# A change to a kernel

A Trainium2 kernel in raw Bass. Each change is traced through the code before it is run; then its result is given, and at the end why.

## The inputs

The reference program's inputs, by name, type and shape:

~~~text
x: float32 [8, 512, 256]
cond_256: float32 [8, 64]
cond_64: float32 [8, 64]
L0_cond_input_basis: float32 [64, 256]
L0_cond_mode_to_rank: float32 [64, 64]
L0_cond_output_basis: float32 [64, 256]
L0_ffn_router_w: float32 [256, 8]
L0_ffn_w1: float32 [8, 256, 512]
L0_ffn_w2: float32 [8, 512, 256]
L1_cond_q_right: float32 [4, 64]
L1_cond_spectral_gate: float32 [1, 1, 1, 64]
L1_ffn_wqkv: float32 [2, 256, 1536]
L1_ffn_q_scale: float32 [2, 64]
L1_ffn_k_scale: float32 [2, 64]
L1_ffn_wo: float32 [2, 512, 256]
L1_ffn_ln_g: float32 [2, 256]
L1_ffn_ln_b: float32 [2, 256]
L1_ffn_w1: float32 [2, 256, 1364]
L1_ffn_b1: float32 [2, 1364]
L1_ffn_w2: float32 [2, 682, 256]
L1_ffn_b2: float32 [2, 256]
~~~

## The kernel

This version passes the check below. Parts that the changes do not touch are left out, as marked.

~~~python
from contextlib import ExitStack
import concourse.bass as bass
from concourse import mybir
from concourse.alu_op_type import AluOpType as ALU
import numpy as np
F32 = mybir.dt.float32
BF16 = mybir.dt.bfloat16
U32 = mybir.dt.uint32
ACT = mybir.ActivationFunctionType
AX = mybir.AxisListType
P = 128
B, T, D = 8, 512, 256
DC = D // P
NW = T // P
K = 64
Q = 32
E, F = 8, 512
FC = F // P
TOP = 2
G = TOP * NW
TILES = TOP * B * T // P + E
PAIRS = TILES // 2
CH = B * NW
MW = K + E
N_MADE = 19
L = 2
H, DH = 8, 64
INNER = H * DH
IC = INNER // P
HID = D * 4 * 2 // 3
HJ = [P] * ((HID - P // 2) // P) + [(HID - P // 2) % P, P // 2]
NJ = len(HJ)
AT = [sum(HJ[:j]) for j in range(NJ)]
FULL = NJ - 2
GATE_AT = [HID + HJ[-1] + AT[j] for j in range(NJ - 1)] + [HID]
MASKED = -1.0e30
LN_EPS = 1e-5
NORM_FLOOR = 1e-24
LN_SHIFT = 2.0 ** 20
class Counter:
    def __init__(self, start=None):
        self.n = dict(start or {})
    def take(self, name, k):
        v = self.n.get(name, 0)
        self.n[name] = v + k
        return v
def window_start(s, l, w):
    return [dict(kind=kind, s=s, l=l, w=w) for kind in ("qkv", "rope", "square_sum", "norm", "turn")]
ORDERS = [line.split() for line in """
    score:0 qkv rope square_sum norm score:1 turn_p:0 turn_p:1 turn turn_p:2 turn_p:3 rr pv:0 turn_r pv:1 fin
    score:0 qkv score:1 rope square_sum turn_p:0 norm turn_p:1 rr turn_p:2 turn turn_p:3 turn_r pv:0 pv:1 fin
    score:0 qkv rope square_sum score:1 turn_p:0 turn_p:1 norm rr turn_p:2 turn_p:3 turn turn_r pv:0 pv:1 fin
    score:0 qkv rope square_sum turn_p:0 turn_p:1 norm score:1 pv:0 rr turn turn_p:2 turn_p:3 turn_r pv:1 fin
""".strip().split("\n")]
def attention_steps(s, l, after, before=None):
    out = []
    for w in range(NW):
        following = window_start(s, l, w + 1) if w + 1 < NW else window_start(*after, 0) if after else []
        following = {x["kind"]: x for x in following}
        for name in ORDERS[w]:
            kind, _, g = name.rstrip("'").partition(":")
            if kind in ("qkv", "rope", "square_sum", "norm", "turn"):
                if kind in following:
                    out.append(following[kind])
                continue
            at_ = (s, l, w)
            if name.endswith("'"):
                at_ = (s, l, w - 1) if w else before and (*before, NW - 1)
            if at_:
                out.append(dict(kind=kind, s=at_[0], l=at_[1], w=at_[2], **(dict(g=int(g)) if g else {})))
    if after is None:
        for name in ORDERS[0]:
            if name.endswith("'"):
                kind, _, g = name.rstrip("'").partition(":")
                out.append(dict(kind=kind, s=s, l=l, w=NW - 1, **(dict(g=int(g)) if g else {})))
    return out
def ffn_steps(s, l, t0=0, n=T):
    def st(kind, **kw):
        return dict(kind=kind, s=s, l=l, t0=t0, n=n, **kw)
    out = [st("wo", c=c) for c in range(DC)] + [st("mean"), st("var"), st("hnorm")]
    out += [st("gate", j=j) for j in range(NJ)] + [st("gelu")]
    out += [st("value", j=j) for j in range(NJ - 1)] + [st("down", c=c) for c in range(DC)]
    return out
def load_steps(s):
    return [dict(kind="load", s=s), dict(kind="rotate", s=s)]
def pick_steps(s):
    return [dict(kind="pick", s=s)]
def lead_steps(w):
    return [dict(kind="lead", s=0, w=w), dict(kind="lead_rot", s=0, w=w)]
def out_steps(s, wins=range(NW)):
    return [dict(kind="out", s=s, wins=list(wins))]
FFN_AT = [3, 6, 9, 14, 14, 20, 20, 21, 23, 23, 23, 27, 27, 27, 31, 31, 31, 37, 37]
TAIL_AT = [4, 25, 33]
LAST_AT = FFN_AT + [33] + [44] * 20
LOAD_AT = [32, 33, 37]
VECTOR_LATER = dict()
SCALAR_LATER = dict()
def own_order(steps, later):
    at = sorted(range(len(steps)),
                key=lambda n: (n + (0 if steps[n].get("fixed") else later.get(steps[n]["kind"], 0)), n))
    return [steps[n] for n in at]
def place(attention, other, where):
    out, j = [], 0
    upto = before_next(attention)
    for i, x in enumerate(attention):
        while j < len(other) and min(where[j], upto) <= i:
            out.append(other[j])
            j += 1
        out.append(x)
    return out + other[j:]
def before_next(attention):
    found = [i for i, x in enumerate(attention) if x["kind"] == "qkv" and x["w"] == 0]
    return found[-1] if found else len(attention)
def head_of(g, hh):
    return 4 * (g // 2) + g % 2 + 2 * hh
USES = dict(qkv=3, turn=2, turn_r=1, wo=1, mean=1, var=1, gate=1, value=1, down=1, load=DC, rotate=DC, lead=1, lead_rot=1, out=NW)
def number(steps, c):
    out = []
    for st in steps:
        st = dict(st)
        kind, s = st["kind"], st["s"]
        st["use"] = c.take("use", len(st["wins"]) if kind == "out" else USES.get(kind, 0))
        if kind in ("qkv", "rope", "square_sum", "norm", "turn", "turn_r", "rr", "fin"):
            st["win"] = c.take("win_" + kind, 1)
        if kind in ("score", "turn_p", "pv"):
            st["grp"] = c.take("grp_" + kind, 2 if kind in ("score", "pv") else 1)
            st["win"] = st["grp"] // 4
        if kind == "wo":
            st["win"] = c.n["grp_pv"] // 4
            if st["c"] == 0:
                c.n["last_wo_first"] = st["use"]
            st["wo_first"] = c.n["last_wo_first"]
        st["ffn"] = c.take("ffn", kind == "down" and st["c"] == DC - 1)
        st["load"] = c.take("load", kind == "load" or kind == "lead" and st["w"] == NW - 1)
        st["pick"] = c.take("pick", kind == "pick")
        st["outs"] = c.take("outs", kind == "out" and st["wins"][-1] == NW - 1)
        for what in ("qkv", "turn", "turn_r", "wo", "gate", "value", "load", "lead"):
            st[what + "_use"] = c.n.get("last_" + what)
        st["x_use"] = c.n.get(f"last_x{s}")
        if kind in USES:
            c.n["last_" + kind] = c.n["use"] - 1
        if kind in ("rotate", "lead_rot", "down"):
            c.n[f"last_x{s}"] = c.n["last_" + kind]
        out.append(st)
    return out
def schedule():
    def section(att, after, before, other, where):
        return place(attention_steps(*att, after, before), other, where)
    c = Counter()
    head = pick_steps(0) + lead_steps(0) + window_start(0, 0, 0)
    for x in reversed(lead_steps(1) + lead_steps(2) + lead_steps(3)):
        head.insert(4, x)
    head = [dict(x, fixed=True) for x in head]
    first = head + section((0, 0), (1, 0), None, pick_steps(1) + load_steps(1), LOAD_AT)
    first = number([dict(x, each=True) if x["kind"] == "qkv" and (x["s"], x["l"]) == (0, 0) else x for x in first], c)
    start = dict(c.n)
    ffn_at, tail_at = FFN_AT, TAIL_AT
    def front(picks):
        return (section((1, 0), (0, 1), (0, 0), ffn_steps(0, 0), ffn_at)
                + section((0, 1), (1, 1), (1, 0), picks + ffn_steps(1, 0), [0] * len(picks) + ffn_at))
    third = section((1, 1), (0, 0), (0, 1), ffn_steps(0, 1) + out_steps(0) + load_steps(0), ffn_at + tail_at)
    fourth = section((0, 0), (1, 0), (1, 1), pick_steps(1) + ffn_steps(1, 1) + out_steps(1) + load_steps(1),
                     [0] + ffn_at + tail_at)
    body = number(front(pick_steps(0)) + third + fourth, c)
    per = {k: c.n[k] - start.get(k, 0) for k in c.n if not k.startswith("last_")}
    for what in ("qkv", "turn", "turn_r"):
        assert c.n["last_" + what] - start["last_" + what] == per["use"], what
    last = number(front([]) + section((1, 1), None, (0, 1), ffn_steps(0, 1) + out_steps(0) + ffn_steps(1, 1, 0, T // 2)
                                           + out_steps(1, range(NW // 2)), LAST_AT)
                  + ffn_steps(1, 1, T // 2, T // 2) + out_steps(1, range(NW // 2, NW)), Counter(start))
    return first, body, last, per
def build(nc, x, cond_256, cond_64, L0_cond_input_basis, L0_cond_mode_to_rank, L0_cond_output_basis,
# ... lines 173 to 176 left out
    NP = 3
    USE, WIN, GRP, FFN, OUTS = per["use"], per["win_qkv"], per["grp_pv"], per["ffn"], per["outs"]
    LOADS = per["load"]
    assert per["pick"] == LOADS
    assert USE % NP == 0 and WIN % 4 == 0 and GRP % 4 == 0
    ITER = B // 2
    hid_d = nc.dram_tensor("hid_rows", [P * CH, K], F32, kind="Internal").ap()
    w1p_d = nc.dram_tensor("w1_folded", [E * K, F], F32, kind="Internal").ap()
    slots_y = nc.dram_tensor("slots_y", [TILES * P, D], F32, kind="Internal").ap()
    SY = slots_y.rearrange("(u a p) d -> u p a d", p=P, a=2)
    x1 = nc.dram_tensor("x_after_moe", [B, P, NW, D], F32, kind="Internal").ap()
    with ExitStack() as whole:
        def scope(stack):
            return (lambda name, shape, dt=F32: stack.enter_context(nc.sbuf_tensor(name, shape, dt)),
                    lambda name, shape, dt=F32: stack.enter_context(nc.psum_tensor(name, shape, dt)),
                    lambda name: stack.enter_context(nc.semaphore(name)))
        sb, _, sem = scope(whole)
        ident = sb("ident", [P, P])
# ... lines 195 to 200 left out
        wo = sb("wo", [P, L, IC, D])
# ... lines 202 to 217 left out
        XROW = x.rearrange("b (w p) d -> b p w d", p=P)
        experts = ExitStack()
        sb_e = lambda name, shape, dt=F32: experts.enter_context(nc.sbuf_tensor(name, shape, dt))
# ... lines 221 to 225 left out
        with ExitStack() as st:
# ... lines 227 to 241 left out
            EQ = sb("EQ", [Q, Q])
            GQ = sb("GQ", [Q, Q])
            HQ = sb("HQ", [Q, Q])
            EHQ = sb("EHQ", [K, Q])
# ... lines 246 to 248 left out
            UT = sb("UT", [K, K])
# ... lines 250 to 258 left out
            gate = sb("gate", [P, 1])
# ... lines 260 to 288 left out
            Z = parts[0][0][0:K, :].rearrange("p (a j n) -> p a j n", a=2, n=MW)
            M = parts[0][1].rearrange("p (j n) -> p j n", n=MW)
# ... lines 291 to 367 left out
            N_SMALL = 8
            N_LATE = 16
            PREP_QN = 5
            PER = 5 * Q - 2
# ... lines 372 to 374 left out
            N_POOL = 28
            ROUND = 1.5 * 2.0 ** 23
            with nc.Block() as block:
# ... lines 378 to 380 left out
                    def small_load(dst, src, what=small_in):
                        sp.dma_start(dst, src, allow_slow_non_contiguous=True).then_inc(what, 16)
                        n[what is small_late] += 1
                    def load_x(b):
                        sp.dma_start(xin[b % 3][:, :, :], XROW[b]).then_inc(x_in[b % 3], 16)
# ... lines 386 to 397 left out
                    def load_w1(e):
                        sp.dma_start(w1m[:, e, :, :], L0_ffn_w1[e].rearrange("(c p) f -> p c f", p=P)
                                     ).then_inc(expert_w1, 16)
# ... lines 401 to 446 left out
                def _(pool):
# ... lines 448 to 475 left out
                    def pool_step(ins):
                        n[0] += 1
                        ins.then_inc(p_prep, 1)
                        pool.wait_ge(p_prep, n[0])
# ... lines 480 to 492 left out
                    QN = n[0]
# ... lines 494 to 502 left out
                    W_, X_, Y_, Z_ = 0, 1, 2, 3
# ... lines 504 to 550 left out
                    def done(mm):
                        n[0] += 1
                        mm.then_inc(pe_prep, 1)
# ... lines 554 to 561 left out
                    def turn_x(b, c):
                        pe.wait_ge(x_in[b % 3], 16 * (b // 3) + 16)
                        if b >= 2:
                            pe.wait_ge(x_copied, DC * (b - 2) + c + 1)
                        for w in range(NW):
                            mm = pe.transpose(turn_bank[b % 2][c][:, w * P:(w + 1) * P],
                                              xin[b % 3][:, w, c * P:(c + 1) * P], ident[:, :])
                        mm.then_inc(x_full, 1)
                    def proj(b, c):
                        if c == 0:
                            pe.wait_ge(x_copied, DC * b + DC)
                            if b >= 2:
                                pe.wait_ge(projT_done, b - 1)
                        half = slice(b % 2 * K, b % 2 * K + K)
                        mm = pe.matmul(proj_bank[b % 2][half, :], basisT[:, c, :], xT[b % 2][:, c, :],
                                       start=(c == 0), stop=(c == DC - 1))
                        if c == DC - 1:
                            mm.then_inc(proj_full, 1)
                    def fold(e, c):
                        if c == 0:
                            pe.wait_ge(expert_w1, 16 * E)
                            pe.wait_ge(projT_done, B)
                            if e >= 2:
                                pe.wait_ge(w1p_copied, e - 1)
                        mm = pe.matmul(proj_bank[e % 2][0:K, :], outbT[:, c, :], w1m[:, e, c, :],
                                       start=(c == 0), stop=(c == DC - 1))
                        if c == DC - 1:
                            mm.then_inc(w1p_full, 1)
                    def router_product():
                        for c in range(DC):
                            mm = pe.matmul(lnb_b[0:K, K:K + E], outbT[:, c, :], rw[:, c, :],
                                           start=(c == 0), stop=(c == DC - 1))
                        mm.then_inc(lnb_full, 1)
# ... lines 595 to 600 left out
                    def run_beside(n_):
                        for _ in range(n_):
                            do, which, c = beside.pop(0)
                            do(which, c)
# ... lines 605 to 614 left out
                    def shift(l, side, o):
                        for j in range(NJ):
                            col, f = side * NJ + j, (GATE_AT if side else AT)[j]
                            for c in range(DC):
                                mm = pe.matmul(o[0:HJ[j], col:col + 1], w1[:, l, c, f:f + HJ[j]], lnb[:, l, c:c + 1],
                                               start=(c == 0), stop=(c == DC - 1))
                        if side == 1:
                            mm.then_inc(shift_full, 1)
# ... lines 623 to 679 left out
                    def step(ins):
                        n[0] += 1
                        ins.then_inc(v_prep, 1)
                        v.wait_ge(v_prep, n[0])
# ... lines 684 to 764 left out
                    def add_shift(l):
                        v.wait_ge(shift_full, l + 1)
                        pmv = tb[l][:, 0:2 * NJ].rearrange("p (s j) -> p s j", s=2)
                        for j, n_ in ((slice(0, FULL), P),) + tuple((slice(j, j + 1), HJ[j]) for j in range(FULL, NJ)):
                            ins = v.tensor_tensor(b1[0:n_, l, :, j], pmv[0:n_, :, j], b1raw[0:n_, l, :, j], ALU.add)
                        ins.then_inc(shift_taken, 1)
# ... lines 771 to 781 left out
                    def best(of, k, biggest):
                        step(v.tensor_reduce(biggest[:, :], of[:, :, :], AX.X, ALU.max))
                        step(v.tensor_tensor(top[:, :, :], of[:, :, :], biggest[:, :].unsqueeze(2).to_broadcast(by_chunk),
                                             ALU.is_equal))
                        step(v.tensor_tensor(top[:, :, :], top[:, :, :], rev[:, :].unsqueeze(1).to_broadcast(by_chunk),
                                             ALU.mult))
                        step(v.tensor_reduce(first_of[:, :], top[:, :, :], AX.X, ALU.max))
                        return v.tensor_tensor(
                            hits[:, :, k, :, :], top[:, :, :].rearrange("p (b w) e -> p b w e", b=B),
                            first_of[:, :].rearrange("p (b w) -> p b w", b=B).unsqueeze(3).to_broadcast([P, B, NW, E]),
                            ALU.is_equal)
# ... lines 793 to 869 left out
                    def copy_x(b, c):
                        a.wait_ge(x_full, b * DC + c + 1)
                        if b >= 2:
                            a.wait_ge(proj_full, b - 1)
                        a.copy(xT[b % 2][:, c, :], turn_bank[b % 2][c][:, :]).then_inc(x_copied, 1)
                    def copy_proj(b):
                        half = slice(b % 2 * K, b % 2 * K + K)
                        a.wait_ge(proj_full, b + 1)
                        a.copy(projT[half, b // 2, :], proj_bank[b % 2][half, :]).then_inc(projT_done, 1)
# ... lines 879 to 910 left out
        with ExitStack() as st:
            sb, ps, sem = scope(st)
            NB = 6
# ... lines 914 to 933 left out
            def wait_done(eng, s, value):
                if not (isinstance(value, int) and value <= 0):
                    eng.wait_ge(s, value)
            def pairs_walk(eng, one):
                with eng.Fori(0, PAIRS // NB - 1) as i:
                    for k in range(NB):
                        one(i * NB + k, k, i, PAIRS)
                for k in range(NB):
                    one(PAIRS - NB + k, k, PAIRS // NB - 1, NB - k)
# ... lines 943 to 945 left out
                    def fetch(u, k):
                        for par in range(2):
                            row_ = sp.value_load(tile_w1[0:1, bass.ds(u * 2 + par, 1)], min_val=0, max_val=(E - 1) * K)
                            sp.dma_start(w1x[k][par * K:(par + 1) * K, :], w1p_d[bass.ds(row_, K), :]).then_inc(w1_in[k], 16)
# ... lines 950 to 952 left out
                    def one(u, k, i, left):
                        sp.wait_ge(y_copied, u * 2 + 3)
                        sp.dma_start(SY[u], yt[k][:, :, :]).then_inc(y_stored[k], 16)
                        if left > NB:
                            fetch(u + NB, k)
# ... lines 958 to 961 left out
                def _(pool):
                    for u in range(PAIRS):
                        if u >= NB:
                            pool.wait_ge(x_full, u - NB + 1)
                        for par in range(2):
                            t = 2 * u + par
                            pool.indirect_dma_start(
                                out=hx[u % NB][:, par, :], out_offset=None, in_=hid_d,
                                in_offset=bass.IndirectOffsetOnAxis(ap=idx[:, t:t + 1], axis=0)
                            ).then_inc(pair_in[u % NB], 16)
                @block.tensor
                def _(pe):
                    def turn_x(u, k, n):
                        pe.wait_ge(pair_in[k], n * 32 + 32)
                        wait_done(pe, xs_done, u)
                        pe.transpose(xb[:, :], hx[k][:, :, :].rearrange("p a r -> p (a r)"), ident[:, :]).then_inc(x_full, 1)
                    def up(u, k, n):
                        pe.wait_ge(w1_in[k % NB], n * 32 + 32)
                        pe.wait_ge(xs_done, u + 1)
                        for j in range(FC):
                            for par in range(2):
                                half = slice(par * K, par * K + K)
                                mm = pe.matmul(ub[k % 2][par][:, j, :], w1x[k % NB][half, j * P:(j + 1) * P],
                                               xs[k % 2][half, :], start=True, stop=True)
                        mm.then_inc(u_full, 1)
                    def down(u, k):
                        for par in range(2):
                            e = pe.value_load(tile_expert[0:1, bass.ds(u * 2 + par, 1)], min_val=0, max_val=E - 1)
                            pe.wait_ge(h_done, u * 2 + (par + 1))
                            if par == 0:
                                pe.wait_ge(y_copied, u * 2 + 1)
                            for j in range(FC):
                                mm = pe.matmul(yb[par][:, 0:D], hT[k % 2][:, par, j, :],
                                               w2m[:, bass.ds(e, 1), j, :].rearrange("p o d -> p (o d)"),
                                               start=(j == 0), stop=(j == FC - 1))
                            mm.then_inc(y_full, 1)
                    def one(u, k, i, left):
                        if left > 2:
                            turn_x(u + 2, (k + 2) % NB, i + (k + 2) // NB)
                        if left > 1:
                            up(u + 1, k + 1, i + (k + 1) // NB)
                        down(u, k)
# ... lines 1004 to 1013 left out
                    def silu(u, k):
                        for par in range(2):
                            v.wait_ge(tanh_done, u * 2 + (par + 1))
                            v.scalar_tensor_tensor(hT[k % 2][:, par, :, :], tanh[par][:, :, :], 1.0, ub[k % 2][par][:, :, :],
                                                   ALU.add, ALU.mult).then_inc(h_done, 1)
                    def one(u, k, i, left):
                        if left > 1:
                            silu(u + 1, k + 1)
                        v.wait_ge(y_full, u * 2 + 2)
                        v.wait_ge(y_stored[k], i * 16 + 16)
                        v.tensor_copy(yt[k][:, 1, :], yb[1][:, 0:D]).then_inc(y_copied, 1)
# ... lines 1025 to 1029 left out
                    def copy_x(u, k):
                        a.wait_ge(x_full, u + 1)
                        a.copy(xs[k % 2][:, :], xb[:, :]).then_inc(xs_done, 1)
                    def act(u, k):
                        a.wait_ge(u_full, u + 1)
                        for par in range(2):
                            wait_done(a, h_done, u * 2 + (par - 1))
                            a.activation(tanh[par][:, :, :], ub[k % 2][par][:, :, :], ACT.Tanh, scale=0.5
                                         ).then_inc(tanh_done, 1)
                    def one(u, k, i, left):
                        if left > 2:
                            copy_x(u + 2, k + 2)
                        if left > 1:
                            act(u + 1, k + 1)
                        a.wait_ge(y_full, u * 2 + 1)
                        a.wait_ge(y_stored[k], i * 16 + 16)
                        a.copy(yt[k][:, 0, :], yb[0][:, 0:D]).then_inc(y_copied, 1)
# ... lines 1047 to 1051 left out
        with ExitStack() as st:
# ... lines 1053 to 1070 left out
            vv = sb("vv", [P, 4, INNER])
            qT = sb("qT", [P, IC, P])
            kT = sb("kT", [P, IC, 2, P])
            nm = sb("nm", [P, 4, 2])
            held = sb("held", [P, 4])
            prob = sb("prob", [P, 4, 2, 2 * P])
            rs = sb("rs", [P, 2, H])
            rr = sb("rr", [P, H])
            pT = sb("pT", [P, 4, 2, 2, P])
            rr_wide = sb("rr_wide", [P, H, DH])
            rb = sb("rb", [P, IC, P])
            oT = sb("oT", [P, IC, T])
            xc = sb("xc", [P, DC, T])
            xsq = sb("xsq", [P, DC, T])
            lnv = sb("lnv", [P, T])
            rstd = lnv
            border = sb("border", [P, 1])
# ... lines 1088 to 1093 left out
            ob = ps("ob", [P, IC, P])
            proj_full = sem("proj_full")
# ... lines 1096 to 1106 left out
            masked = sem("masked")
            exp_done = sem("exp_done")
            pt_full = sem("pt_full")
            pt_taken = [sem(f"pt_taken{i}") for i in range(2)]
            pv_done = sem("pv_done")
            inverted = sem("inverted")
            o_ready = sem("o_ready")
            xsq_ready = sem("xsq_ready")
            xsum_ready = sem("xsum_ready")
            var_in = sem("var_in")
            rstd_ready = sem("rstd_ready")
            h_ready = sem("h_ready")
            gelu_done = sem("gelu_done")
# ... lines 1120 to 1129 left out
            def at(count, i, per_body, mul=1, add=0):
                return i * (per_body * mul) + (count * mul + add)
            def wait(eng, s, value):
                if not (isinstance(value, int) and value <= 0):
                    eng.wait_ge(s, value)
            def wait_taken(eng, u, i):
                eng.wait_ge(proj_taken[u % NP], at(u // NP, i, USE // NP, 1, 1))
            def wait_full(eng, u, i):
                eng.wait_ge(proj_full, at(u, i, USE, 1, 1))
                return pj[u % NP]
            def xs(s, c, t0=0, n=T):
                return xT[s][:, c, 1 - c + t0:1 - c + t0 + n]
            def walk(eng, one, later):
                for st in own_order(first, later):
                    one(st, 0)
                with eng.Fori(0, ITER - 1) as i:
                    for st in own_order(body, later):
                        one(st, i)
                for st in own_order(last, later):
                    one(st, ITER - 1)
            def move_p(eng, copy, st, i):
                g = st["grp"]
                n = 2 if st["w"] else 1
                eng.wait_ge(pt_full, at(g, i, GRP, 1, 1))
                wait(eng, pv_done, at(g, i, GRP, 1, -3))
                copy(pT[:, g % 4, :, 0:n, :], pt[g % 2][:, :, 0:n, :]).then_inc(pt_taken[g % 2], 1)
            with nc.Block() as block:
                @block.sync
                def _(sp):
                    def fetch(n):
                        sp.dma_start(x1tok[:, :, :], XROW[n]).then_inc(loaded, 16)
                    def fetch_again(n):
                        sp.dma_start(x1out[:, :, :], x1[n]).then_inc(reloaded, 16)
# ... lines 1163 to 1195 left out
                def _(pe):
                    pe.wait_ge(edge, 1)
                    def bank(u, i):
                        wait(pe, proj_taken[u % NP], at(u // NP, i, USE // NP))
                        return pj[u % NP]
                    def one(st, i):
# ... lines 1202 to 1213 left out
                        elif kind == "lead":
                            pe.wait_ge(mixed, w + 1)
                            o = bank(u, i)
                            for c in range(DC):
                                mm = pe.transpose(o[:, c * P:(c + 1) * P], x1tok[:, w, c * P:(c + 1) * P], ident[:, :])
                            mm.then_inc(proj_full, 1)
                        elif kind == "lead_rot":
                            wait_taken(pe, st["lead_use"], i)
                            o = bank(u, i)
                            for co in range(DC):
                                for c in range(DC):
                                    mm = pe.matmul(o[:, co * P:(co + 1) * P], rot[:, c, co * P:(co + 1) * P],
                                                   x1T[:, c, w * P:(w + 1) * P], start=(c == 0), stop=(c == DC - 1))
                            mm.then_inc(proj_full, 1)
                        elif kind == "rotate":
                            wait_taken(pe, st["load_use"] - 1, i)
                            wait_taken(pe, st["load_use"], i)
                            for co in range(DC):
                                o = bank(u + co, i)
                                for c in range(DC):
                                    mm = pe.matmul(o[:, :], rot[:, c, co * P:(co + 1) * P], x1T[:, c, :],
                                                   start=(c == 0), stop=(c == DC - 1))
                                mm.then_inc(proj_full, 1)
                        elif kind == "qkv":
                            if w == 0 or st.get("each"):
                                wait_taken(pe, st["x_use"] - 1, i)
                                wait_taken(pe, st["x_use"], i)
                            for k in range(3):
                                o = bank(u + k, i)
                                for c in range(DC):
                                    mm = pe.matmul(o[:, :], xs(s, c, w * P, P), wqkv[:, l, c, k * INNER:(k + 1) * INNER],
                                                   start=(c == 0), stop=(c == DC - 1))
                                mm.then_inc(proj_full, 1)
                        elif kind == "turn":
                            pe.wait_ge(rope_done, at(st["win"], i, WIN, 1, 1))
                            for k in range(2):
                                o = bank(u + k, i)
                                for c in range(IC):
                                    mm = pe.transpose(o[:, c * P:(c + 1) * P], roped[:, k, c * P:(c + 1) * P],
                                                      ident[:, :])
                                mm.then_inc(proj_full, 1)
                        elif kind == "score":
                            g = st["grp"]
                            wait(pe, masked, at(g, i, GRP))
                            if st["g"] == 0:
                                wait_taken(pe, st["turn_use"] - 1, i)
# ... lines 1260 to 1266 left out
                                                   kT[r, head // 2, :, :].rearrange("p a b -> p (a b)")[:, 0:n],
                                                   start=True, stop=True)
                                    if hh == 1:
                                        mm.then_inc(s_full, 1)
                        elif kind == "turn_p":
                            g = st["grp"]
                            pe.wait_ge(exp_done, at(g, i, GRP, 1, 1))
                            wait(pe, pt_taken[g % 2], at(g // 2, i, GRP // 2))
                            for hh in range(2):
                                for k in range(2 if w else 1):
                                    mm = pe.transpose(pt[g % 2][:, hh, k, :], prob[:, g % 4, hh, k * P:(k + 1) * P],
                                                      ident[:, :])
                            mm.then_inc(pt_full, 1)
                        elif kind == "pv":
                            g, win = st["grp"], st["win"]
                            for par in range(2):
                                pe.wait_ge(pt_taken[par], at(g // 2, i, GRP // 2, 1, 1))
                            if st["g"] == 0:
                                wait(pe, o_ready, at(win, i, WIN))
                            slots = [(w % 2, win % 4)] + ([(1 - w % 2, (win - 1) % 4)] if w else [])
                            for hh in range(2):
                                for k, (slot, v_at) in enumerate(slots):
                                    for par in range(2):
                                        head = head_of(2 * st["g"] + par, hh)
                                        mm = pe.matmul(ob[par * DH:(par + 1) * DH, head // 2, :],
                                                       vv[:, v_at, head * DH:(head + 1) * DH],
                                                       pT[:, (g + par) % 4, hh, slot, :],
                                                       start=(k == 0), stop=(k == len(slots) - 1))
                            mm.then_inc(pv_done, 2)
                        elif kind == "turn_r":
                            pe.wait_ge(inverted, at(st["win"], i, WIN, 2, 2))
                            o = bank(u, i)
                            for c in range(IC):
                                mm = pe.transpose(o[:, c * P:(c + 1) * P],
                                                  rr_wide[:, 2 * c:2 * c + 2, :].rearrange("p h d -> p (h d)"),
                                                  ident[:, :])
                            mm.then_inc(proj_full, 1)
                        elif kind == "wo":
                            pe.wait_ge(o_ready, at(st["win"], i, WIN))
                            o = bank(u, i)
                            for k in range(IC):
                                mm = pe.matmul(o[:, 0:tn], wo[:, l, k, st["c"] * P:(st["c"] + 1) * P], oT[:, k, t0:t1],
                                               start=(k == 0), stop=(k == IC - 1))
                            mm.then_inc(proj_full, 1)
                        elif kind == "mean":
                            pe.wait_ge(xsum_ready, at(st["ffn"], i, FFN, 1, 1))
                            o = bank(u, i)
                            pe.matmul(o[:, 0:tn], mean_w[:, :], xsq[:, 0, t0:t1], start=True, stop=True).then_inc(proj_full, 1)
                        elif kind == "var":
                            pe.wait_ge(var_in, at(st["ffn"], i, FFN, 1, 1))
                            o = bank(u, i)
                            pe.matmul(o[:, 0:tn], mean_w[:, :], xsq[:, 0, t0:t1], start=True, stop=True).then_inc(proj_full, 1)
                        elif kind in ("gate", "value"):
                            j = st["j"]
# ... lines 1321 to 1352 left out
                def _(a):
                    a.preload_act_table_set("natural_log_exp_and_others")
                    def one(st, i):
# ... lines 1356 to 1381 left out
                        elif kind == "norm":
                            win = st["win"]
                            a.wait_ge(floored, at(win, i, WIN, 1, 1))
                            a.activation(lns[:, :], ss[:, :], ACT.Ln, scale=LN_SHIFT).then_inc(logged, 1)
                            a.wait_ge(logged, at(win, i, WIN, 1, 1))
                            a.activation(rn[:, :], lns[:, :], ACT.Exp, scale=-0.5, bias=consts[:, 1:2]
                                         ).then_inc(norm_ready, 1)
                        elif kind == "turn":
                            wait(a, s_full, at(st["win"], i, WIN, 4))
                            for k in range(2):
                                o = wait_full(a, u + k, i)
                                dst = kT[:, :, st["win"] % 2, :] if k else qT[:, :, :]
                                a.copy(dst, o[:, :].rearrange("p (c t) -> p c t", c=IC)
                                       ).then_inc(proj_taken[(u + k) % NP], 1)
                        elif kind == "score":
                            n = 2 * P if w else P
                            for par in range(2):
                                g = st["grp"] + par
                                a.wait_ge(masked, at(g, i, GRP, 1, 1))
                                for hh in range(2):
                                    head = head_of(2 * st["g"] + par, hh)
                                    ins = a.activation(prob[:, g % 4, hh, 0:n], prob[:, g % 4, hh, 0:n], ACT.Exp,
                                                       bias=nm[:, g % 4, hh:hh + 1], scale=-1.0,
                                                       accum_out=rs[:, st["win"] % 2, head:head + 1])
                                ins.then_inc(exp_done, 1)
                        elif kind == "turn_p":
                            if st["grp"] % 2:
                                move_p(a, a.copy, st, i)
                        elif kind == "turn_r":
                            wait(a, o_ready, at(st["win"], i, WIN))
                            o = wait_full(a, u, i)
                            a.copy(rb[:, :, :], o[:, :].rearrange("p (c t) -> p c t", c=IC)
                                   ).then_inc(proj_taken[u % NP], 1)
                        elif kind == "mean":
                            wait_taken(a, u, i)
                            a.activation(xsq[:, :, t0:t1], xc[:, :, t0:t1], ACT.Square).then_inc(xsq_ready, 1)
                        elif kind == "var":
                            o = wait_full(a, u, i)
                            a.activation(lnv[:, t0:t1], o[:, 0:tn], ACT.Ln, bias=consts[:, 0:1]).then_inc(proj_taken[u % NP], 1)
                            wait_taken(a, u, i)
                            a.activation(rstd[:, t0:t1], lnv[:, t0:t1], ACT.Exp, scale=-0.5).then_inc(rstd_ready, 1)
                        elif kind == "gate":
                            j = st["j"]
                            o = wait_full(a, u, i)
                            if j == NJ - 1:
                                a.activation(hid[0:HJ[j], j, t0:t1], o[0:HJ[j], 0:tn], ACT.Identity,
                                             bias=b1[0:HJ[j], l, 0, j:j + 1])
                                a.copy(gb[0:HJ[j], j, t0:t1], o[HJ[j]:P, 0:tn]).then_inc(proj_taken[u % NP], 1)
                            else:
                                a.activation(gb[0:HJ[j], j, t0:t1], o[0:HJ[j], 0:tn], ACT.Identity,
                                             bias=b1[0:HJ[j], l, 1, j:j + 1]).then_inc(proj_taken[u % NP], 1)
                        elif kind == "gelu":
                            wait_taken(a, st["gate_use"], i)
# ... lines 1435 to 1470 left out
                def _(v):
                    def one(st, i):
# ... lines 1473 to 1512 left out
                        elif kind == "norm":
                            win = st["win"]
                            v.wait_ge(added, at(win, i, WIN, 1, 1))
                            v.wait_ge(norm_ready, at(win, i, WIN, 1, 1))
                            v.tensor_tensor(
                                roped[:, :, :].rearrange("p k (h d) -> p (k h) d", h=H),
                                direct[:, :, :].rearrange("p k (h d) -> p (k h) d", h=H),
                                rn[:, :].unsqueeze(2).to_broadcast([P, 2 * H, DH]), ALU.mult).then_inc(rope_done, 1)
                        elif kind == "score":
                            n = 2 * P if w else P
                            for par in range(2):
                                g = st["grp"] + par
                                v.wait_ge(s_full, at(g, i, GRP, 1, 1))
                                wait(v, pt_full, at(g, i, GRP, 1, -3))
                                v.memset(held[:, g % 4:g % 4 + 1], 0.0)
                                for hh in range(2):
                                    ins = v.tensor_tensor_reduce(
                                        prob[:, g % 4, hh, 0:n], sc[par][:, hh, 0:n], mask[:, w % 2, 0:n], -1.0, 3.0e38,
                                        ALU.add, ALU.min, nm[:, g % 4, hh:hh + 1])
                                ins.then_inc(masked, 1)
                        elif kind == "turn_p":
                            if st["grp"] % 2 == 0:
                                move_p(v, v.tensor_copy, st, i)
                        elif kind == "rr":
                            win = st["win"]
                            wait(v, o_ready, at(win, i, WIN))
                            v.wait_ge(exp_done, at(win, i, WIN, 4, 4))
                            v.reciprocal(rr[:, :], rs[:, win % 2, :]).then_inc(inverted, 1)
                            v.wait_ge(inverted, at(win, i, WIN, 2, 1))
                            v.tensor_copy(rr_wide[:, :, :], rr[:, :].unsqueeze(2).to_broadcast([P, H, DH])
                                          ).then_inc(inverted, 1)
                        elif kind == "fin":
                            win = st["win"]
                            wait_taken(v, st["turn_r_use"], i)
                            v.wait_ge(pv_done, at(win, i, WIN, 4, 4))
                            v.tensor_tensor(oT[:, :, w * P:(w + 1) * P], ob[:, :, :], rb[:, :, :], ALU.mult
                                            ).then_inc(o_ready, 1)
                        elif kind == "wo":
                            o = wait_full(v, u, i)
                            x_ = xT[s][:, st["c"], 1 + t0:1 + t1]
                            v.tensor_tensor(x_, o[:, 0:tn], x_, ALU.add).then_inc(proj_taken[u % NP], 1)
                            if st["c"] == DC - 1:
                                wait_taken(v, st["wo_first"], i)
# ... lines 1556 to 1563 left out
                        elif kind == "mean":
# ... lines 1565 to 1567 left out
                            for c in range(DC):
                                ts = t0 + (c > 0 and t0 > 0)
                                ins = v.tensor_tensor(xc[:, c, ts:t1], xs(s, c, ts, t1 - ts), o[:, ts - t0:tn], ALU.subtract)
                            ins.then_inc(proj_taken[u % NP], 1)
                        elif kind == "var":
                            v.wait_ge(xsq_ready, at(st["ffn"], i, FFN, 1, 1))
# ... lines 1574 to 1614 left out
    scale = np.power(base[None, :], power[:, None]).astype(f)
    scale = np.concatenate([scale, scale], axis=-1)
# ... lines 1617 to 1620 left out
_INS = ["x", "cond_256", "cond_64", "L0_cond_input_basis", "L0_cond_mode_to_rank", "L0_cond_output_basis",
# ... lines 1622 to 1624 left out
def kernel(**inputs):
# ... lines 1626 to 1631 left out
    for name in _INS + ["rotary"]:
        a = rotary_tables() if name == "rotary" else _np.ascontiguousarray(inputs[name])
        arrays[f"in_{name}_dram"] = a
        args.append(nc.dram_tensor(f"in_{name}_dram", a.shape, _mybir.dt.from_np(a.dtype), kind="ExternalInput").ap())
    args.append(nc.dram_tensor("out_0_dram", (B, T, D), F32, kind="ExternalOutput").ap())
# ... lines 1637 to 1640 left out
~~~

## The check

Each version is built for the chip and then run in the instruction-level simulator with its race detector on. The run must end, and the outputs must be finite and agree with the reference within bounds. A version can fail by a data race, a semaphore race, a deadlock, NaN or inf, wrong values, a read of memory that it has not written, or a refusal by the build. The simulator fills memory that was never written with NaN and refuses most reads of bytes that still belong to an earlier tile.

## Change 1, to the kernel above

~~~diff
--- before.py
+++ after.py
@@ -47,10 +47,10 @@
 def window_start(s, l, w):
     return [dict(kind=kind, s=s, l=l, w=w) for kind in ("qkv", "rope", "square_sum", "norm", "turn")]
 ORDERS = [line.split() for line in """
-    score:0 qkv rope square_sum norm score:1 turn_p:0 turn_p:1 turn turn_p:2 turn_p:3 rr pv:0 turn_r pv:1 fin
-    score:0 qkv score:1 rope square_sum turn_p:0 norm turn_p:1 rr turn_p:2 turn turn_p:3 turn_r pv:0 pv:1 fin
-    score:0 qkv rope square_sum score:1 turn_p:0 turn_p:1 norm rr turn_p:2 turn_p:3 turn turn_r pv:0 pv:1 fin
-    score:0 qkv rope square_sum turn_p:0 turn_p:1 norm score:1 pv:0 rr turn turn_p:2 turn_p:3 turn_r pv:1 fin
+    score:0 qkv rope square_sum norm scale:0 score:1 scale:1 turn_p:0 turn_p:1 scale:2 turn scale:3 turn_p:2 turn_p:3 pv:0 pv:1 fin
+    score:0 qkv score:1 rope scale:0 square_sum turn_p:0 scale:1 norm scale:2 turn_p:1 turn_p:2 scale:3 turn turn_p:3 pv:0 pv:1 fin
+    score:0 qkv rope square_sum scale:0 score:1 scale:1 turn_p:0 turn_p:1 scale:2 norm scale:3 turn_p:2 turn_p:3 turn pv:0 pv:1 fin
+    score:0 qkv rope scale:0 square_sum scale:1 turn_p:0 turn_p:1 norm score:1 pv:0 scale:2 turn scale:3 turn_p:2 turn_p:3 pv:1 fin
 """.strip().split("\n")]
 def attention_steps(s, l, after, before=None):
     out = []
@@ -113,16 +113,16 @@
     return found[-1] if found else len(attention)
 def head_of(g, hh):
     return 4 * (g // 2) + g % 2 + 2 * hh
-USES = dict(qkv=3, turn=2, turn_r=1, wo=1, mean=1, var=1, gate=1, value=1, down=1, load=DC, rotate=DC, lead=1, lead_rot=1, out=NW)
+USES = dict(qkv=3, turn=2, skip=1, wo=1, mean=1, var=1, gate=1, value=1, down=1, load=DC, rotate=DC, lead=1, lead_rot=1, out=NW)
 def number(steps, c):
     out = []
     for st in steps:
         st = dict(st)
         kind, s = st["kind"], st["s"]
         st["use"] = c.take("use", len(st["wins"]) if kind == "out" else USES.get(kind, 0))
-        if kind in ("qkv", "rope", "square_sum", "norm", "turn", "turn_r", "rr", "fin"):
+        if kind in ("qkv", "rope", "square_sum", "norm", "turn", "fin"):
             st["win"] = c.take("win_" + kind, 1)
-        if kind in ("score", "turn_p", "pv"):
+        if kind in ("score", "scale", "turn_p", "pv"):
             st["grp"] = c.take("grp_" + kind, 2 if kind in ("score", "pv") else 1)
             st["win"] = st["grp"] // 4
         if kind == "wo":
@@ -134,7 +134,7 @@
         st["load"] = c.take("load", kind == "load" or kind == "lead" and st["w"] == NW - 1)
         st["pick"] = c.take("pick", kind == "pick")
         st["outs"] = c.take("outs", kind == "out" and st["wins"][-1] == NW - 1)
-        for what in ("qkv", "turn", "turn_r", "wo", "gate", "value", "load", "lead"):
+        for what in ("qkv", "turn", "wo", "gate", "value", "load", "lead"):
             st[what + "_use"] = c.n.get("last_" + what)
         st["x_use"] = c.n.get(f"last_x{s}")
         if kind in USES:
@@ -159,11 +159,12 @@
         return (section((1, 0), (0, 1), (0, 0), ffn_steps(0, 0), ffn_at)
                 + section((0, 1), (1, 1), (1, 0), picks + ffn_steps(1, 0), [0] * len(picks) + ffn_at))
     third = section((1, 1), (0, 0), (0, 1), ffn_steps(0, 1) + out_steps(0) + load_steps(0), ffn_at + tail_at)
-    fourth = section((0, 0), (1, 0), (1, 1), pick_steps(1) + ffn_steps(1, 1) + out_steps(1) + load_steps(1),
-                     [0] + ffn_at + tail_at)
+    fourth = section((0, 0), (1, 0), (1, 1),
+                     pick_steps(1) + [dict(kind="skip", s=1)] + ffn_steps(1, 1) + out_steps(1) + load_steps(1),
+                     [0, 0] + ffn_at + tail_at)
     body = number(front(pick_steps(0)) + third + fourth, c)
     per = {k: c.n[k] - start.get(k, 0) for k in c.n if not k.startswith("last_")}
-    for what in ("qkv", "turn", "turn_r"):
+    for what in ("qkv", "turn"):
         assert c.n["last_" + what] - start["last_" + what] == per["use"], what
     last = number(front([]) + section((1, 1), None, (0, 1), ffn_steps(0, 1) + out_steps(0) + ffn_steps(1, 1, 0, T // 2)
                                            + out_steps(1, range(NW // 2)), LAST_AT)
@@ -1074,11 +1075,9 @@
             nm = sb("nm", [P, 4, 2])
             held = sb("held", [P, 4])
             prob = sb("prob", [P, 4, 2, 2 * P])
-            rs = sb("rs", [P, 2, H])
-            rr = sb("rr", [P, H])
+            rs = sb("rs", [P, 4, 2])
+            rr = sb("rr", [P, 4, 2])
             pT = sb("pT", [P, 4, 2, 2, P])
-            rr_wide = sb("rr_wide", [P, H, DH])
-            rb = sb("rb", [P, IC, P])
             oT = sb("oT", [P, IC, T])
             xc = sb("xc", [P, DC, T])
             xsq = sb("xsq", [P, DC, T])
@@ -1110,6 +1109,7 @@
             pt_taken = [sem(f"pt_taken{i}") for i in range(2)]
             pv_done = sem("pv_done")
             inverted = sem("inverted")
+            scaled = sem("scaled")
             o_ready = sem("o_ready")
             xsq_ready = sem("xsq_ready")
             xsum_ready = sem("xsum_ready")
@@ -1234,6 +1234,9 @@
                                     mm = pe.matmul(o[:, :], rot[:, c, co * P:(co + 1) * P], x1T[:, c, :],
                                                    start=(c == 0), stop=(c == DC - 1))
                                 mm.then_inc(proj_full, 1)
+                        elif kind == "skip":
+                            o = bank(u, i)
+                            pe.transpose(o[:, 0:P], ident[:, :], ident[:, :]).then_inc(proj_full, 1)
                         elif kind == "qkv":
                             if w == 0 or st.get("each"):
                                 wait_taken(pe, st["x_use"] - 1, i)
@@ -1270,7 +1273,7 @@
                                         mm.then_inc(s_full, 1)
                         elif kind == "turn_p":
                             g = st["grp"]
-                            pe.wait_ge(exp_done, at(g, i, GRP, 1, 1))
+                            pe.wait_ge(scaled, at(g, i, GRP, 1, 1))
                             wait(pe, pt_taken[g % 2], at(g // 2, i, GRP // 2))
                             for hh in range(2):
                                 for k in range(2 if w else 1):
@@ -1293,14 +1296,6 @@
                                                        pT[:, (g + par) % 4, hh, slot, :],
                                                        start=(k == 0), stop=(k == len(slots) - 1))
                             mm.then_inc(pv_done, 2)
-                        elif kind == "turn_r":
-                            pe.wait_ge(inverted, at(st["win"], i, WIN, 2, 2))
-                            o = bank(u, i)
-                            for c in range(IC):
-                                mm = pe.transpose(o[:, c * P:(c + 1) * P],
-                                                  rr_wide[:, 2 * c:2 * c + 2, :].rearrange("p h d -> p (h d)"),
-                                                  ident[:, :])
-                            mm.then_inc(proj_full, 1)
                         elif kind == "wo":
                             pe.wait_ge(o_ready, at(st["win"], i, WIN))
                             o = bank(u, i)
@@ -1399,19 +1394,18 @@
                                 g = st["grp"] + par
                                 a.wait_ge(masked, at(g, i, GRP, 1, 1))
                                 for hh in range(2):
-                                    head = head_of(2 * st["g"] + par, hh)
                                     ins = a.activation(prob[:, g % 4, hh, 0:n], prob[:, g % 4, hh, 0:n], ACT.Exp,
                                                        bias=nm[:, g % 4, hh:hh + 1], scale=-1.0,
-                                                       accum_out=rs[:, st["win"] % 2, head:head + 1])
+                                                       accum_out=rs[:, g % 4, hh:hh + 1])
                                 ins.then_inc(exp_done, 1)
                         elif kind == "turn_p":
                             if st["grp"] % 2:
                                 move_p(a, a.copy, st, i)
-                        elif kind == "turn_r":
-                            wait(a, o_ready, at(st["win"], i, WIN))
-                            o = wait_full(a, u, i)
-                            a.copy(rb[:, :, :], o[:, :].rearrange("p (c t) -> p c t", c=IC)
-                                   ).then_inc(proj_taken[u % NP], 1)
+                        elif kind == "fin":
+                            if st["wo_use"] is not None:
+                                wait_full(a, st["wo_use"], i)
+                            a.wait_ge(pv_done, at(st["win"], i, WIN, 4, 4))
+                            a.copy(oT[:, :, w * P:(w + 1) * P], ob[:, :, :]).then_inc(o_ready, 1)
                         elif kind == "mean":
                             wait_taken(a, u, i)
                             a.activation(xsq[:, :, t0:t1], xc[:, :, t0:t1], ACT.Square).then_inc(xsq_ready, 1)
@@ -1533,20 +1527,19 @@
                         elif kind == "turn_p":
                             if st["grp"] % 2 == 0:
                                 move_p(v, v.tensor_copy, st, i)
-                        elif kind == "rr":
-                            win = st["win"]
-                            wait(v, o_ready, at(win, i, WIN))
-                            v.wait_ge(exp_done, at(win, i, WIN, 4, 4))
-                            v.reciprocal(rr[:, :], rs[:, win % 2, :]).then_inc(inverted, 1)
-                            v.wait_ge(inverted, at(win, i, WIN, 2, 1))
-                            v.tensor_copy(rr_wide[:, :, :], rr[:, :].unsqueeze(2).to_broadcast([P, H, DH])
-                                          ).then_inc(inverted, 1)
-                        elif kind == "fin":
-                            win = st["win"]
-                            wait_taken(v, st["turn_r_use"], i)
-                            v.wait_ge(pv_done, at(win, i, WIN, 4, 4))
-                            v.tensor_tensor(oT[:, :, w * P:(w + 1) * P], ob[:, :, :], rb[:, :, :], ALU.mult
-                                            ).then_inc(o_ready, 1)
+                        elif kind == "skip":
+                            o = wait_full(v, u, i)
+                            v.tensor_copy(held[:, 0:1], o[:, 0:1]).then_inc(proj_taken[u % NP], 1)
+                        elif kind == "scale":
+                            g = st["grp"]
+                            n = 2 * P if w else P
+                            v.wait_ge(exp_done, at(g, i, GRP, 1, 1))
+                            v.reciprocal(rr[:, g % 4, :], rs[:, g % 4, :]).then_inc(inverted, 1)
+                            v.wait_ge(inverted, at(g, i, GRP, 1, 1))
+                            for hh in range(2):
+                                ins = v.tensor_scalar(prob[:, g % 4, hh, 0:n], prob[:, g % 4, hh, 0:n],
+                                                      rr[:, g % 4, hh:hh + 1], None, ALU.mult)
+                            ins.then_inc(scaled, 1)
                         elif kind == "wo":
                             o = wait_full(v, u, i)
                             x_ = xT[s][:, st["c"], 1 + t0:1 + t1]
~~~

### Trace

1. Hunks in order.
   - ORDERS: `rr` and `turn_r` leave; `scale:0..3` enter. Each line goes from 16 to 18 tokens.
   - USES and `number`: `turn_r=1` becomes `skip=1`; `scale` gets a `grp`.
   - `schedule`: one `skip` in the fourth section; the `turn_r` assertion goes.
   - Buffers: `rs`, `rr` become [P, 4, 2]; `rr_wide`, `rb` go; semaphore `scaled` is new.
   - PE: `skip` transpose into a `pj` bank; `turn_p` waits `scaled`; the `turn_r` block goes.
   - ACT: `accum_out` goes to `rs[:, g % 4, hh]`; `turn_r` goes; `fin` is now an ACT copy of `ob` to `oT`.
   - VectorE: `rr` and `fin` go; `skip` copies one column to `held[:, 0:1]`; `scale` multiplies `prob` by `rr`.

2. Does `USE % NP == 0` still hold? The body has four sections of four windows, so 16 `turn_r` uses leave and one `skip` enters. The change is -15, a multiple of 3. The assertions on `last_qkv` and `last_turn` need equal counts of uses after those steps in `first` and `body`. `place` puts every other step no later than `upto`, the w=0 `qkv` at index 3*18+1 = 55, and the order beyond it is the same line 4 in both. Both assertions hold. `GRP` is 64 and `WIN` is 16.

3. The longer lines move the fixed positions. Do FFN steps still fall in legal places? In a body section `wo` sits at 3 and 6, and the last `down` at 37, before the next sample's `qkv` at 55. `st["win"] = c.n["grp_pv"] // 4` at index 3 or 6 precedes `pv:0` of window 0 (index 15), so it counts whole windows. In `last`, the half FFN starts at 44. Fins of windows 0 and 1 are at 17 and 35, and `pv:0` of window 2 is at 36+15 = 51. The `wo` for tokens 0 to 255 therefore waits for exactly the windows it reads. The window 3 `qkv` at 37 has already been issued on PE before that `wo`. Closed.

4. Is the list order a valid order for all waits, or can engines block each other? Line 1: scale 0 and 1 precede turn_p 0 and 1; scale 2 and 3 precede turn_p 2 and 3. Line 2: scale 0, turn_p 0, scale 1, scale 2, turn_p 1, turn_p 2, scale 3, turn_p 3. Line 3: scale 0, 1, turn_p 0, 1, scale 2, 3, turn_p 2, 3. Line 4: scale 0, 1, turn_p 0, 1, score:1, pv:0, scale 2, 3, turn_p 2, 3. Every `scale` follows its `score`, and `turn` follows both `norm` and `score:1`, as `s_full` at 4*win needs. Each `pv` follows the two `turn_p` it consumes. Every wait points to an earlier step, so no cycle forms.

5. `scale` on values. For g=0: ACT increments `exp_done` to 1 after the second head; VectorE waits 1, `reciprocal` raises `inverted` to 1, the wait for 1 passes, two `tensor_scalar` run, `scaled` becomes 1, and PE's turn_p waits 1. For g=5 in a body trip i, the values are 64i+6 throughout. The wait on `inverted` matters: the Trainium skill's VectorE page says a per-partition scalar just written by the engine can be read stale without a semaphore. The code has that wait. The increment on the head-1 multiply also covers head 0, because that queue is strict FIFO.

6. Can a slot be reused too early? VectorE's `score` for g waits `pt_full` at g-3, so turn_p of g-4 is finished, and that followed `scaled` g-3. This covers `prob`, `rr` and VectorE's read of `rs`. ACT overwrites `rs[:, g % 4]` only after `masked` g+1, which follows that same wait. `nm` follows likewise through `exp_done`. For g=4: `pt_full` >= 1, hence `scaled` >= 1, hence the reciprocal of group 0 is over.

7. Are the values right? `prob` has queries on partitions, and `rs[:, g % 4, hh]` is the row sum of the same group and head. Scaling rows before the transpose equals scaling the output per head and query. Window 0 uses n = P in the exp, the scale and turn_p's k range. The operands are fp32 SBUF with a [P, 1] scalar, legal on VectorE. No unwritten column is touched.

8. `fin` on ACT: is `oT` overwritten while an old `wo` reads it? `wait_full(a, st["wo_use"], i)` waits for the last `wo` matmul. In the first body section `last_wo` is unset at entry, but both `wo` are placed at 3 and 6, before `fin` at 17, so the value is local. In `first` it is None and no `wo` has run. `last` starts from `Counter(start)` and again meets `wo` first. `pv_done` at 4*win+4 covers both pv steps; the next `pv:0` waits `o_ready` at win, so PE and ACT do not meet in the `ob` bank. ACT reading PSUM is legal.

9. Waits that left with the removed blocks. VectorE lost `pv_done` in `fin`. Could a `vv` slot be rewritten while pv reads it? The writer lies in left-out lines, but the schedule bounds it: move_p waits `pv_done` at g-3, and turn_p:2 of window win gives 4*win-1, met at 4*win on VectorE; turn_p:3 does the same on ACT. The next `qkv` writes a slot four windows apart, whose last reader that count covers. Could `roped` be rewritten while `turn` reads it? VectorE's `score:0` waits `s_full`, and PE's score waits the turn's `proj_taken`, so the transposes are over before the next `norm`. Both close without the removed waits.

10. `skip`: PE waits the bank, transposes `ident` into `o[:, 0:P]`, and raises `proj_full`. VectorE waits it, copies one column, and raises `proj_taken[u % NP]`, the one taker for that use. Its place is index 0 of the fourth section, so VectorE's next step is `score:0`, whose memset writes `held[:, 0:1]` again. Is that an unordered write pair? Both are VectorE instructions on a strict FIFO queue, nothing reads `held` in the printed lines, and waits for `s_full` and `pt_full` stand between. The Trainium skill warns of same-engine read after write, which this is not; of a plain write after write it says nothing more. A strict detector could object, and this stays a small residue.

11. Space falls: `rr_wide` and `rb` each give back 2 KiB per partition. One semaphore is added. No PSUM tensor is added.

12. Weighing: the counts, the use parity, the order of steps and each slot reuse close on printed lines. The riskiest new access is ACT's write of `oT`, closed by `wait_full(a, st["wo_use"], i)` with `pv_done`; the `held` double write is second. The forecast is that the version passes.

Verdict before the run: it passes the check (chance of passing: 82 in 100).

### Result

The version failed with a data race.

~~~text
RaceCondition: Single-core race (core 0)
WRITE(held) without proper synchronization with prior op WRITE(held) which is DVE instruction #1306, but this WRITE is only synchronized with DVE instructions through #1304.
Prior Instruction I-11315 : DVE TensorCopy wait:S[proj_full]>=R[DVE_tmp_11312] out=[dt.float32@held_set:[[4, 128], [1, 1]]] in=[dt.float32@pj0_set:[[512, 128], [1, 1]]]  update:S[proj_taken0]++1
Current Instruction I-11320 : DVE Memset wait:S[pt_full]>=R[DVE_tmp_11207] out=[dt.float32@held_set:[[4, 128], [1, 1]]] mode=Const constant=0 
~~~

## Trying a fix

Step 10 found this pair and left it as residue: DVE #1306 is the `skip` copy into `held[:, 0:1]`; the following `score:0` memset is ordered only through #1304. The copy raises `proj_taken0`, but VectorE waits on it nowhere between. That wait must be supplied.

~~~diff
--- before.py
+++ after.py
@@ -1531,4 +1531,5 @@
                             o = wait_full(v, u, i)
                             v.tensor_copy(held[:, 0:1], o[:, 0:1]).then_inc(proj_taken[u % NP], 1)
+                            wait_taken(v, u, i)
                         elif kind == "scale":
                             g = st["grp"]
~~~

VectorE now waits for the copy's own increment before the memset. The bank's next increment, for use `u + 3`, needs a PE write that itself waits for this count, so it cannot disturb the wait. No count, buffer or cycle is added. The remaining risk is a fault hidden later: the rest of the fourth section, later trips or the shorter `last` schedule. Their printed waits appear to close, so passing is likely. Chance of passing: 83 in 100.

The patched version passed the check.

The pass confirms that `wait_taken(v, u, i)` after the copy orders the two `held` writes, in every trip that the check ran; the patched version was not run on a chip. It cures the fault and keeps the whole change. Nothing printed calls for another mend. The later faults that the forecast feared did not appear.

## Why change 1 failed

The deciding rule comes from the message: queue order on VectorE does not count as ordering two writes. In the passing kernel, of the printed lines only the memsets write `held`, and the `pt_full` wait orders one after the write four groups earlier. No printed line reads `held`; if no left-out line does either, whichever write lands last alters no result, and harm on a chip is unlikely (not run).

The trace in hindsight. Step 10 set the pair aside on "Both are VectorE instructions on a strict FIFO queue" and "waits for `s_full` and `pt_full` stand between". The first is issue order, which this detector does not take for completion. The second was never followed to an increment: tracing `s_full` back through PE's `wait_taken(pe, st["turn_use"] - 1, i)` would have shown that, in the printed lines, the `skip` use is not among those waited for, and the `pt_full` count of `g - 3` is met by a `turn_p` of the window before, placed ahead of `skip`. The patched version supplies the missing link on VectorE itself.

The same step foresaw that "A strict detector could object" and still left the pair as "a small residue"; the detector reported it although no printed line reads `held`. Step 12 then ranked this second and forecast a pass.

Step 5 used FIFO differently, and soundly: PE does wait on `scaled`, and a wait on one VectorE compute instruction's increment also covers the earlier ones. Its example is misplaced, harmlessly: group 5 belongs to `first`, where `i` is 0, and the body's groups start at 16.

To carry over. When a new VectorE step writes bytes that another VectorE step also writes, look before the later write for an explicit drain, or for a wait that leads back, directly or through other engines, to an increment on the earlier write or on a compute instruction that the engine executes after it. On VectorE, queue order and an unread buffer do not satisfy this race detector.
